# A change to a kernel

A Trainium2 kernel in raw Bass. Each change is traced through the code before it is run; then its result is given, and at the end why.

## The inputs

The reference program's inputs, by name, type and shape:

~~~text
x: float32 [6250, 128]
src: int32 [200000]
dst: int32 [200000]
L0_gnn_w: float32 [256, 128]
L0_gnn_a: float32 [128, 1]
L1_gnn_W: float32 [128, 128]
L1_gnn_A_left: float32 [4, 32, 1]
L1_gnn_A_right: float32 [4, 32, 1]
L1_gnn_residual_projection: float32 [128, 128]
~~~

## The kernel

This version passes the check below. Parts that the changes do not touch are left out, as marked.

~~~python
from contextlib import ExitStack
import concourse.bass as bass
from concourse import mybir
F32 = mybir.dt.float32
BF16 = mybir.dt.bfloat16
I32 = mybir.dt.int32
U32 = mybir.dt.uint32
ALU = mybir.AluOpType
ACT = mybir.ActivationFunctionType
AX = mybir.AxisListType
RMAX = bass.bass_isa.ReduceOp.max
P = 128
C = 128
# ... lines 14 to 55 left out
NBK = 49
PAIRS = 25
SCORE_COLS = 32
GX = 7
# ... lines 60 to 78 left out
def bin_windows(nc, k, PQ, rows, wide_rows, src_rows, X, x, src, dst, e0):
    NB, RING, E = NBK, 3, dst.shape[0]
    LANE_G, BLK_G, SUB_B, SUB_T, SPREADS = 8, 7, 7, 6, 4
    HALF, LATE = W_T // 2, 8
    EARLY = W_T - LATE
    SAME, FIRST, SECOND = 37 * W_T, FIRST_WINDOWS, 4
    F32R = mybir.dt.float32r
    with Stage(nc) as ctx:
        def sb(name, shape, dt=F32):
            return ctx.enter_context(nc.sbuf_tensor(f"bin_{name}", shape, dt))
# ... lines 89 to 124 left out
        with nc.Block() as block:
# ... lines 126 to 151 left out
            def _(dve):
# ... lines 153 to 166 left out
                def find(n):
                    if n >= RING:
                        dve.wait_ge(s["base"], n - RING + 1)
                        dve.wait_ge(s["payload"], n - RING + 1)
# ... lines 171 to 193 left out
                def sum_rank(n):
# ... lines 195 to 198 left out
                    nc.vector.tensor_reduce(rank_sum[:, n % 2, :], rank_ps, AX.X, ALU.add).then_inc(s["rank_summed"], 1)
# ... lines 200 to 237 left out
            def _(pe):
# ... lines 239 to 245 left out
                def rank(n):
# ... lines 247 to 258 left out
                    halves = eq.rearrange("p (h x) -> p h x", h=2)
# ... lines 260 to 295 left out
                def project(n):
                    pe.wait_ge(s["x_in_sbuf"], n + 1)
                    if n >= 2:
                        pe.wait_ge(s["low"], n - 1)
                    nc.tensor.matmul(prod[:, n % 2, 0:2 * C], xt[:, n % 2, :], k.w0, start=True, stop=False, skip_group_check=True
                                     ).then_inc(s["product"], 1)
                def take_off(n):
                    if n == 0:
                        pe.wait_ge(s["const"], 1)
                    pe.wait_ge(s["high"], n + 1)
# ... lines 306 to 322 left out
            def _(act):
                def spread_key(n):
# ... lines 325 to 335 left out
                    nc.scalar.copy(key_b, k.key[:, n, :].unsqueeze(2).to_broadcast([P, W_T, HALF])).then_inc(s["key_spread"], 1)
                def take_base(n):
# ... lines 338 to 340 left out
                    nc.scalar.copy(base_sum[:], base_ps).then_inc(s["base_summed"], 1)
# ... lines 342 to 348 left out
                def place_late(n):
# ... lines 350 to 352 left out
                    nc.scalar.activation(lanes[:, EARLY:W_T], far[:], ACT.Relu, scale=-1.0, bias=k.one_col[:]).then_inc(s["late_lanes"], 1)
# ... lines 354 to 359 left out
                def take_raw(n):
# ... lines 361 to 366 left out
                    nc.scalar.copy(raw[:, n % 2, :], slots_ps).then_inc(s["raw"], 1)
                def take_bytes(n):
# ... lines 369 to 372 left out
                    nc.scalar.copy(as_bytes[0:2 * NB, n % 2, :], turned).then_inc(s["bytes"], 1)
                def take_x(n):
# ... lines 375 to 377 left out
                    nc.scalar.copy(xt[:, n % 2, :], xps).then_inc(s["x_in_sbuf"], 1)
                def take_high(n):
                    act.wait_ge(s["product"], n + 1)
                    nc.scalar.copy(PQ[:, n, 0, :], prod[:, n % 2, 0:2 * C]).then_inc(s["high"], 1)
                def take_low(n):
                    act.wait_ge(s["rest"], n + 1)
                    nc.scalar.copy(PQ[:, n, 1, :], prod[:, n % 2, 0:2 * C]).then_inc(s["low"], 1)
# ... lines 385 to 409 left out
def score_edges(nc, k, PQ, rows, e0, den_out, flag, edges):
    NB, PER = NBK, 13
    R = PAIRS * PER
    HOTS, EARLY, RING, LANES = 3, 3, 4, 3
# ... lines 414 to 421 left out
    with Stage(nc) as ctx:
        def sb(name, shape, dt=F32):
            return ctx.enter_context(nc.sbuf_tensor(f"sc_{name}", shape, dt))
# ... lines 425 to 434 left out
        hot = sb("onehot", [P, HOTS, 4, 2, 2, P], F32R)
# ... lines 436 to 438 left out
        lane_pairs = sb("lane_pairs", [P, 2, 2, NB, 2], BF16)
# ... lines 440 to 444 left out
        halves = (slice(0, PAIRS), slice(PAIRS, NB))
# ... lines 446 to 486 left out
        with nc.Block() as block:
            @block.sync
            def _(sp):
                for pair in range(PAIRS):
# ... lines 491 to 493 left out
                    for j in range(2 if pair == 0 else 0, 6):
                        if pair >= 1 or j >= 2:
                            used = last_group_step(pair, j - 2) if j >= 2 else last_group_step(pair - 1, j + 4)
                            sp.wait_ge(s["hot"], used + 1)
                            sp.wait_ge(s["away"], late_steps(used + 1))
                        load_score_rows(sp, k, rows, pair, j, 8, got[:, j % 2], loaded[j % 2])
                    if pair >= 1:
                        sp.wait_ge(s["hot"], last_group_step(pair - 1, 6) + 1)
                    load_score_rows(sp, k, rows, pair, 6, 1, last_got[:], last_loaded)
            @block.vector
            def _(dve):
                ch = Chain(dve, s["chain"])
                def make(r):
# ... lines 507 to 511 left out
                    nc.vector.tensor_scalar(hot[:, r % HOTS, 0:early, :, 0:nw, :], bytes_of(r)[:, 0:early, :, 0:nw, :],
                                            k.part1[:, 0:1], None, ALU.is_equal).then_inc(s["hot"], 1)
# ... lines 514 to 520 left out
                def take_rest(pair):
                    n0, nw = 2 * pair, (2 if pair < PAIRS - 1 else 1)
                    dve.wait_ge(s["part_high"], pair + 1)
                    if pair >= 1:
                        dve.wait_ge(s["part_middle"], pair)
                        dve.wait_ge(s["parts"], pair)
                    nc.vector.tensor_tensor(rest[:, 0:nw], e0[:, n0:n0 + nw, 0:NB], ep[:, pair % 2, 0:nw, :, 0], ALU.subtract
                                            ).then_inc(s["part_rest"], 1)
                def take_low(pair):
                    nw = 2 if pair < PAIRS - 1 else 1
                    dve.wait_ge(s["part_middle"], pair + 1)
                    nc.vector.tensor_tensor(ep[:, pair % 2, 0:nw, :, 2], rest[:, 0:nw], ep[:, pair % 2, 0:nw, :, 1], ALU.subtract
                                            ).then_inc(s["parts"], 1)
                def lane_hot(pair, i):
                    c = pair * DEN + i
                    o, b0 = den_items(pair)[i]
                    if c >= LANES:
                        dve.wait_ge(s["added"], c - LANES + 1)
                    if i == 0:
                        dve.wait_ge(s["staged"], pair + 1)
                    compare_lanes(nc, k, ohs[:, c % LANES], lane_pairs[:, pair % 2, o, b0:b0 + GX, :]).then_inc(s["lane_hot"], 1)
# ... lines 542 to 559 left out
                for r in range(LAST):
# ... lines 561 to 575 left out
                    for pair in due("low", r):
                        take_low(pair)
# ... lines 578 to 581 left out
                nc.vector.tensor_reduce(den_out[:, 0:NB], nps[:, 0:3 * NB].rearrange("p (i q) -> p i q", q=3), AX.X, ALU.add)
            @block.tensor
            def _(pe):
                def gather(r):
                    pair, step, b0, w, nw = of(r)
                    pe.wait_ge(s["hot"], r + 1)
# ... lines 588 to 590 left out
                    for u in range(0, w, 2):
# ... lines 592 to 594 left out
                        for b in range(u, u + v):
                            for q in range(2):
                                nc.tensor.matmul(z[:, b, 0:nw, :], PQ[:, b0 + b, q, 0:C], hot[:, r % HOTS, b, 0, 0:nw, :],
                                                 start=(b == u and q == 0), stop=False)
                        for n in range(nw):
                            for q in range(2):
                                ins = nc.tensor.matmul(z[:, u:u + v, n, :], PQ[:, 2 * pair + n, q, C:2 * C], hot[:, r % HOTS, u:u + v, 1, n, :],
                                                       start=False, stop=(n == nw - 1 and q == 1))
                    ins.then_inc(s["z"], 1)
                def dot(pair, j):
# ... lines 605 to 607 left out
                    for q in range(4 if j < 6 else 1):
                        zu = zl[:, (steps_of(pair) + 2 * j + q // 2) % RING, q % 2 * 512:(q % 2 + 1) * 512].rearrange("p (b n l) -> p b n l", n=2, l=P)
# ... lines 610 to 621 left out
                def add(pair, i):
# ... lines 623 to 627 left out
                    for b in range(GX):
                        at = 3 * (b0 + b)
                        ins = nc.tensor.matmul(nps[:, at:at + 3], ohs[:, c % LANES, b, :], ep[:, pair % 2, o, b0 + b, :],
                                               start=False, stop=False, skip_group_check=True)
                    ins.then_inc(s["added"], 1)
                pe.wait_ge(s["const"], 1)
                for r in range(LAST + 1):
# ... lines 635 to 643 left out
                    pair, step = divmod(r - 2, PER)
# ... lines 645 to 652 left out
            def _(act):
                def make(r):
# ... lines 655 to 664 left out
                    nc.scalar.activation(hot[:, r % HOTS, EARLY, :, 0:nw, :], away[:, :, 0:nw, :], ACT.Relu,
                                         bias=k.one_col[:, 0:1], scale=-1.0).then_inc(s["late_hot"], 1)
                def positive(r):
                    pair, step, b0, w, nw = of(r)
                    act.wait_ge(s["z"], r + 1)
                    if r >= RING:
                        of_pair, of_step = divmod(r - RING, PER)
                        act.wait_ge(s["dotted"], group_of(of_pair, of_step // 2) + 1)
                    z = zps[:, r % 2].rearrange("p (b n l) -> p b n l", n=2, l=P)[:, 0:w, 0:nw, :]
                    y = zl[:, r % RING].rearrange("p (b n l) -> p b n l", n=2, l=P)[:, 0:w, 0:nw, :]
                    nc.scalar.activation(y, z, ACT.Relu, scale=1.0 - ALPHA).then_inc(s["positive"], 1)
                def keep(pair):
# ... lines 677 to 679 left out
                    nc.scalar.copy(dots[:], dps[:, pair % 2, :]).then_inc(s["kept"], 1)
                def exponent(pair):
                    act.wait_ge(s["turned"], pair + 1)
                    for o in range(2 if pair < PAIRS - 1 else 1):
                        t = tps[:].rearrange("p (u o) r -> p u o r", o=2)
                        for u in range(2):
                            nc.scalar.activation(
                                e0[:, 2 * pair + o, u:48:2].rearrange("p (j q) -> p j q", q=4),
                                t[:, u, o, :].rearrange("p (q j) -> p j q", j=SCORE_COLS)[:, 0:6, :], ACT.Exp)
                        ins = nc.scalar.activation(e0[:, 2 * pair + o, 48:49], t[:, 0, o, 6:7], ACT.Exp)
                    ins.then_inc(s["exp"], 1)
                def take_high(pair):
                    n0, nw = 2 * pair, (2 if pair < PAIRS - 1 else 1)
                    act.wait_ge(s["exp"], pair + 1)
                    if pair >= 2:
                        act.wait_ge(s["added"], (pair - 1) * DEN)
                    nc.scalar.copy(ep[:, pair % 2, 0:nw, :, 0], e0[:, n0:n0 + nw, 0:NB]).then_inc(s["part_high"], 1)
                def take_middle(pair):
                    nw = 2 if pair < PAIRS - 1 else 1
                    act.wait_ge(s["part_rest"], pair + 1)
                    nc.scalar.copy(ep[:, pair % 2, 0:nw, :, 1], rest[:, 0:nw]).then_inc(s["part_middle"], 1)
                def stage(pair):
# ... lines 702 to 704 left out
                    nc.scalar.copy(lane_pairs[:, pair % 2, 0:nw], k.SL[:, 0, 2 * pair:2 * pair + nw, 0:NB].unsqueeze(3)
                                   .to_broadcast([P, nw, NB, 2])).then_inc(s["staged"], 1)
                act.wait_ge(s["const"], 1)
                make(0)
                for r in range(LAST):
                    if r + 1 < R and of(r + 1)[3] > EARLY:
                        make(r + 1)
                    if 1 <= r <= R:
                        positive(r - 1)
                    for pair in due("keep", r):
                        keep(pair)
                    for pair in due("exponent", r):
                        exponent(pair)
                    for pair in due("stage", r):
                        stage(pair)
                    for pair in due("high", r):
                        take_high(pair)
                    for pair in due("middle", r):
                        take_middle(pair)
def compare_lanes(nc, k, out, lanes):
    pairs = [P, GX, P // 2, 2]
    return nc.vector.tensor_tensor(out.rearrange("p i (u v) -> p i u v", v=2),
                                   k.iota_b[:].rearrange("p (u v) -> p u v", v=2).unsqueeze(1).to_broadcast(pairs),
                                   lanes.unsqueeze(2).to_broadcast(pairs), ALU.is_equal)
# ... lines 729 to 735 stand in the diff
        def sb(name, shape, dt=F32):
            return ctx.enter_context(nc.sbuf_tensor(f"l0_{name}", shape, dt))
        def ps(name, shape, dt=F32):
# ... lines 739 to 752 stand in the diff
        def chunk(c):
            return slice(c * GX, (c + 1) * GX)
        def wait_scaled(eng, c):
            late = len([i for i in BY_SCALAR if i <= c])
            if c in BY_SCALAR:
                eng.wait_ge(s["scaled_late"], late)
            else:
                eng.wait_ge(s["scaled"], c + 1 - late)
        with nc.Block() as block:
            @block.sync
            def _(sp):
                for u in range(R):
                    n, g = divmod(u, PER)
                    if u >= LOADS:
                        sp.wait_ge(s["hot"], u - LOADS + 1)
                    sp.dma_start(got[:, u % LOADS], src_rows[n, g * GX:(g + 1) * GX].rearrange("b l -> (b l)").partition_broadcast(P)
                                 ).then_inc(loaded[u % LOADS], 16)
            @block.vector
            def _(dve):
                ch = Chain(dve, s["chain"])
                def scale(c):
                    nc.vector.tensor_tensor(xs[:, chunk(c), :], X[:, chunk(c), :],
                                            rden[:, chunk(c)].unsqueeze(2).to_broadcast([P, GX, C]), ALU.mult).then_inc(s["scaled"], 1)
                def part_rest(c):
                    wait_scaled(dve, c)
                    dve.wait_ge(s["part_high"], c + 1)
                    nc.vector.tensor_tensor(xs[:, chunk(c), :], xs[:, chunk(c), :], parts[:, chunk(c), 0, :], ALU.subtract
                                            ).then_inc(s["part_rest"], 1)
                def part_low(c):
                    dve.wait_ge(s["part_middle"], c + 1)
                    nc.vector.tensor_tensor(parts[:, chunk(c), 2, :], xs[:, chunk(c), :], parts[:, chunk(c), 1, :], ALU.subtract
                                            ).then_inc(s["part_low"], 1)
                def make(u):
                    dve.wait_ge(loaded[u % LOADS], 16 * (u // LOADS + 1))
                    if u >= RING:
                        dve.wait_ge(s["gathered"], u - RING + 1)
                    nc.vector.tensor_scalar(hot[:, u % RING].rearrange("p i l -> p (i l)"), got[:, u % LOADS], k.part1[:, 0:1],
                                            None, ALU.is_equal).then_inc(s["hot"], 1)
                def weigh(t):
                    n, g = divmod(t, PER)
# ... lines 793 to 805 stand in the diff
                def average(n):
                    dve.wait_ge(s["stats"], n + 1)
# ... lines 808 to 824 stand in the diff
                    if c < PER:
                        part_rest(c)
                    if c - 1 < PER:
# ... lines 828 to 859 stand in the diff
                    n, g = divmod(t, PER)
                    pe.wait_ge(s["hot"], t + 1)
                    if n == 0:
# ... lines 863 to 868 stand in the diff
                                                   parts[:, g * GX + i, q, :], start=(q == 0), stop=(q == 2))
# ... lines 870 to 883 stand in the diff
                        gather(t + 2)
                    if t >= 0:
                        add_up(t)
            @block.scalar
            def _(act):
                def scale(c):
                    for b in range(c * GX, (c + 1) * GX):
                        ins = nc.scalar.activation(xs[:, b, :], X[:, b, :], ACT.Copy, scale=rden[:, b:b + 1])
                    ins.then_inc(s["scaled_late"], 1)
                def part_high(c):
                    wait_scaled(act, c)
                    nc.scalar.copy(parts[:, chunk(c), 0, :], xs[:, chunk(c), :]).then_inc(s["part_high"], 1)
# ... lines 896 to 911 stand in the diff
                    nc.scalar.copy(lane_pairs[:, n % 2], k.SL[:, 1, n, 0:NB].unsqueeze(2).to_broadcast([P, NB, 2])
                                   ).then_inc(s["staged"], 1)
                stage(0)
                act.wait_ge(s["chain"], 2)
                part_high(0)
                scale(2)
                part_high(1)
                part_middle(0)
                part_high(2)
                part_middle(1)
                part_high(3)
                part_middle(2)
                for t in range(R):
                    c = t + 4
                    if c < PER:
                        if c in BY_SCALAR:
                            scale(c)
# ... lines 929 to 936 stand in the diff
    return S[:, 10:45, :].rearrange("p b c -> p (b c)").bitcast(BF16).rearrange("p (u a x) -> p u a x", u=AHEAD_1, a=2)
def place_of_rows(k, got, S, u):
    if u < LOADS_1:
        return got[:, u], k.rows_loaded[u], 16
    if u < LOADS_1 + AHEAD_1:
        return rows_ahead(S)[:, u - LOADS_1], k.rows_ahead[u - LOADS_1], 16
    turn, slot = divmod(u - LOADS_1 - AHEAD_1, LOADS_1)
    return got[:, slot], k.rows_loaded[slot], 16 * (turn + 2)
def load_rows(sp, k, got, S, wide_rows, u):
    b, g = divmod(u, NBK // GX)
    to, arrives, _ = place_of_rows(k, got, S, u)
    sp.dma_start(to.rearrange("p a x -> p (a x)"),
                 wide_rows[g, 2 * b:2 * b + 2].rearrange("a i l -> (a i l)").partition_broadcast(P)).then_inc(arrives, 16)
def norm_and_project(nc, k, X, mean_var, hp, R, got, S, wide_rows):
    NB, PER = NBK, 3
    HW, W = C + 2 * HEADS, 2 * C + 2 * HEADS
    G = -(-NB // PER)
    with Stage(nc) as ctx:
        def sb(name, shape, dt=F32):
            return ctx.enter_context(nc.sbuf_tensor(f"np_{name}", shape, dt))
        def ps(name, shape):
            return ctx.enter_context(nc.psum_tensor(f"np_{name}", shape, F32))
        s = {n: ctx.semaphore("np_" + n) for n in (
            "chain", "deviation", "normed", "turned", "turned_in_sbuf", "product", "high", "kept", "rest", "middle", "low")}
# ... lines 961 to 969 left out
        with nc.Block() as block:
# ... lines 971 to 975 left out
            def _(dve):
                ch = Chain(dve, s["chain"])
                def norm(g):
                    for b in range(g * PER, g * PER + count(g)):
                        ins = nc.vector.tensor_scalar(X[:, b, :], X[:, b, :], mean_var[:, b, 0:1], rstd[:, b:b + 1], ALU.subtract, ALU.mult)
                    ins.then_inc(s["normed"], 1)
                def take_rest(g):
                    dve.wait_ge(s["high"], g + 1)
                    if g >= 2:
                        dve.wait_ge(s["low"], g - 1)
                    nc.vector.tensor_tensor(rest[:, g % 2, 0:count(g), :], product(g), hp[:, blocks(g), 0, :], ALU.subtract
                                            ).then_inc(s["rest"], 1)
                def take_low(g):
                    dve.wait_ge(s["middle"], g + 1)
                    nc.vector.tensor_tensor(hp[:, blocks(g), 2, :], rest[:, g % 2, 0:count(g), :], hp[:, blocks(g), 1, :],
                                            ALU.subtract).then_inc(s["low"], 1)
# ... lines 992 to 997 left out
                for g in range(G + 1):
                    if g + 2 < G:
                        norm(g + 2)
                    if g < G:
                        take_rest(g)
                    if g >= 1:
                        take_low(g - 1)
# ... lines 1005 to 1029 left out
            def _(act):
                def take_turned(g):
# ... lines 1032 to 1034 left out
                    nc.scalar.copy(xt[:, g % 2, 0:count(g), :], tps[:, g % 2, 0:count(g) * C].rearrange("p (i c) -> p i c", c=C)
                                   ).then_inc(s["turned_in_sbuf"], 1)
                def take_high(g):
                    act.wait_ge(s["product"], g + 1)
                    nc.scalar.copy(hp[:, blocks(g), 0, :], product(g)).then_inc(s["high"], 1)
                def keep(g):
                    nc.scalar.copy(R[:, blocks(g), :], rps[:, g % 2, 0:count(g) * C].rearrange("p (i c) -> p i c", c=C)
                                   ).then_inc(s["kept"], 1)
                def take_middle(g):
                    act.wait_ge(s["rest"], g + 1)
                    nc.scalar.copy(hp[:, blocks(g), 1, :], rest[:, g % 2, 0:count(g), :]).then_inc(s["middle"], 1)
# ... lines 1046 to 1048 left out
                for g in range(G):
                    if g + 1 < G:
                        take_turned(g + 1)
                    take_high(g)
                    keep(g)
                    take_middle(g)
def layer1(nc, k, hp, got, wide_rows, spare, X, S, den4):
    NB, PER, AHEAD = NBK, NBK // GX, 9
    R = NB * PER
    RING = AHEAD + 2
    CW, HP, FIRST = C + HEADS, 3 * HEADS, 28
    SPLIT, F32R = 3, mybir.dt.float32r
    with Stage(nc) as ctx:
        def sb(name, shape, dt=F32):
            return ctx.enter_context(nc.sbuf_tensor(f"l1_{name}", shape, dt))
        def ps(name, shape, dt=F32):
            return ctx.enter_context(nc.psum_tensor(f"l1_{name}", shape, dt))
        s = {n: ctx.semaphore("l1_" + n) for n in (
            "chain", "const", "hot", "scored", "absent", "first_read", "last_read", "first_lifted", "last_lifted", "top", "all", "negated", "exp", "staged", "lane", "lane_wide", "gathered",
            "messages", "last_message", "weights", "high", "low", "added", "taken", "summed")}
        hot = sb("onehot", [P, RING + 2, GX, P], BF16)
        src_hot, dst_hot = hot[:, 0:2], hot[:, 2:]
        win = sb("lane_pairs", [P, 2, NB, 2], BF16)
# ... lines 1072 to 1074 left out
        lane, lane_wide = sb("lane", [P, 2, GX, P], BF16), sb("lane_wide", [P, 2, GX, P], F32R)
        halves, lows = sb("message_halves", [P, 2, SPLIT, 2, CW], F32R), sb("low_sums", [P, 2, CW])
        msg = spare[:, 0:2 * GX * CW].rearrange("p (h i c) -> p h i c", h=2, c=CW)
        gps = ps("gathered", [P, 2, 1024])
        sps = ps("scores", [P, 2, 512])
        acc = ps("acc", [P, 2, 512])
        with nc.Block() as block:
            @block.sync
            def _(sp):
                for u in range(LOADS_1 + AHEAD_1, R):
                    turn = (u - LOADS_1 - AHEAD_1) // LOADS_1
                    sp.wait_ge(s["hot"], u - LOADS_1 + 1 if turn else u - LOADS_1 - AHEAD_1 + 1)
                    load_rows(sp, k, got, S, wide_rows, u)
            @block.vector
            def _(dve):
                ch = Chain(dve, s["chain"])
                def make(u):
                    rows, arrived, count = place_of_rows(k, got, S, u)
                    dve.wait_ge(arrived, count)
                    if u >= RING:
                        dve.wait_ge(s["gathered"], u - RING + 1)
# ... lines 1096 to 1098 left out
                    nc.vector.tensor_scalar(hot[:, at:to + 1:to - at].rearrange("p a i l -> p a (i l)"), rows,
                                            k.part1[:, 0:1], None, ALU.is_equal).then_inc(s["hot"], 1)
                def take_scores(b, bank, i, j):
                    nc.vector.tensor_reduce(
                        parts[:, i:j, :], sps[:, bank, 0:(j - i) * HP].rearrange("p (i q e) -> p i e q", q=3, e=HEADS),
                        AX.X, ALU.add).then_inc(s["last_read" if bank else "first_read"], 1)
# ... lines 1105 to 1129 left out
                def weigh(t):
                    b, g = divmod(t, PER)
                    dve.wait_ge(s["gathered"], t + 1)
                    if g == 0:
                        dve.wait_ge(s["exp"], b + 1)
                    if t >= 2:
                        dve.wait_ge(s["added"], t - 1)
# ... lines 1137 to 1141 left out
                    ).then_inc(s["messages"], 1)
                def take_low(t):
                    dve.wait_ge(s["high"], t + 1)
                    nc.vector.tensor_tensor(halves[:, t % 2, :, 1, :], msg[:, t % 2, 0:SPLIT, :], halves[:, t % 2, :, 0, :],
                                            ALU.subtract).then_inc(s["low"], 1)
                def find_lanes(t):
                    b, g = divmod(t, PER)
                    dve.wait_ge(s["staged"], b + 1)
                    if t >= 2:
                        dve.wait_ge(s["lane_wide"], t - 1)
                    compare_lanes(nc, k, lane[:, t % 2], win[:, b % 2, g * GX:(g + 1) * GX, :]).then_inc(s["lane"], 1)
# ... lines 1153 to 1173 left out
                dve.wait_ge(s["taken"], NB)
# ... lines 1175 to 1177 left out
            def _(pool):
                def add_low(b):
                    pool.wait_ge(s["taken"], b + 1)
                    nc.gpsimd.tensor_tensor(S[:, b, :], S[:, b, :], lows[:, b % 2, 0:C], ALU.add)
                    nc.gpsimd.tensor_tensor(den4[:, b, :], den4[:, b, :], lows[:, b % 2, C:CW], ALU.add).then_inc(s["summed"], 1)
# ... lines 1183 to 1190 left out
            def _(pe):
                def exclude(b, bank, i, j):
                    nc.tensor.matmul(sps[:, bank, 0:(j - i) * HP].rearrange("p (i c) -> p i c", c=HP)[:, :, 0:HEADS], never[:],
                                     absent[:, b % 2, i:j].unsqueeze(2).to_broadcast([P, j - i, HEADS]), start=True, stop=False,
                                     skip_group_check=True)
                def add_scores(u):
# ... lines 1197 to 1206 left out
                    pe.wait_ge(s["hot"], u + 1)
                    for i in range(GX):
# ... lines 1209 to 1211 left out
                        nc.tensor.matmul(o, dst_hot[:, u % RING, i, :], hp[:, n, :, C + HEADS:C + 2 * HEADS], start=False, stop=False,
                                         skip_group_check=True)
# ... lines 1214 to 1216 left out
                def gather(t):
# ... lines 1218 to 1224 left out
                    ins.then_inc(s["gathered"], 1)
                def add_up(t):
                    b, g = divmod(t, PER)
                    pe.wait_ge(s["messages"], t + 1)
                    pe.wait_ge(s["weights"], t + 1)
                    pe.wait_ge(s["lane_wide"], t + 1)
                    if g == 0 and b >= 2:
                        pe.wait_ge(s["taken"], b - 1)
# ... lines 1233 to 1237 left out
                    pe.wait_ge(s["low"], t + 1)
                    for i in range(SPLIT):
                        last = g == PER - 1 and i == SPLIT - 1
                        ins = nc.tensor.matmul(acc[:, b % 2, 0:2 * CW], lane_wide[:, t % 2, i, :],
                                               halves[:, t % 2, i].rearrange("p h c -> p (h c)"), start=False, stop=last,
                                               skip_group_check=True)
                    ins.then_inc(s["added"], 1)
# ... lines 1245 to 1253 left out
            def _(act):
                def stage(b):
                    if b >= 2:
                        act.wait_ge(s["lane"], (b - 1) * PER)
                    nc.scalar.copy(win[:, b % 2], k.SL[:, 0, 0:NB, b].unsqueeze(2).to_broadcast([P, NB, 2])).then_inc(s["staged"], 1)
                def find_absent(b):
                    if b >= 2:
                        act.wait_ge(s["scored"], (b - 1) * PER)
                    nc.scalar.activation(absent[:, b % 2], k.SL[:, 0, 0:NB, b], ACT.Relu, scale=-1.0).then_inc(s["absent"], 1)
                def exponent(b):
# ... lines 1264 to 1266 left out
                    nc.scalar.activation(neg[:, b % 2:b % 2 + 1], k.m_all[:, b:b + 1], ACT.Copy, scale=-1.0).then_inc(s["negated"], 1)
# ... lines 1268 to 1273 left out
                def copy_weights(t):
# ... lines 1275 to 1277 left out
                    if t >= 2:
                        act.wait_ge(s["added"], t - 1)
                    nc.scalar.copy(msg[:, t % 2, :, C:CW], weight[:, b % 2, g * GX:(g + 1) * GX, :]).then_inc(s["weights"], 1)
                def widen(t):
                    act.wait_ge(s["lane"], t + 1)
                    nc.scalar.copy(lane_wide[:, t % 2], lane[:, t % 2]).then_inc(s["lane_wide"], 1)
                def take_high(t):
                    act.wait_ge(s["messages"], t + 1)
                    act.wait_ge(s["weights"], t + 1)
                    nc.scalar.copy(halves[:, t % 2, :, 0, :], msg[:, t % 2, 0:SPLIT, :]).then_inc(s["high"], 1)
# ... lines 1288 to 1294 left out
                def take(b):
                    act.wait_ge(s["added"], (b + 1) * PER)
                    if b >= 2:
                        act.wait_ge(s["summed"], b - 1)
                    nc.scalar.copy(lows[:, b % 2, :], acc[:, b % 2, CW:2 * CW])
                    nc.scalar.copy(S[:, b, :], acc[:, b % 2, 0:C])
                    nc.scalar.copy(den4[:, b, :], acc[:, b % 2, C:CW]).then_inc(s["taken"], 1)
# ... lines 1302 to 1322 left out
class General:
# ... lines 1324 to 1329 left out
        def sb(name, shape, dt=F32):
            return ctx.enter_context(nc.sbuf_tensor(f"{tag}_{name}", shape, dt))
# ... lines 1332 to 1348 left out
    def prepare(self, nc, k, ctx, src, dst):
# ... lines 1350 to 1355 left out
        with nc.Block() as block:
# ... lines 1357 to 1362 left out
            def _(act):
                act.wait_ge(ready, 1)
                for acc in self.accs:
                    act.dma_start(self.blocks(acc), zero[:]).then_inc(zs, 16)
# ... lines 1367 to 1378 left out
def general_project(nc, k, g, name, X, weights, stores):
    width = weights.shape[1]
    tag = f"{g.tag}_{name}"
    with Stage(nc) as ctx:
# ... lines 1383 to 1386 left out
        picked, turned, xt_ok, mul, staged, stored = (pair(n) for n in (
            "picked", "turned_ok", "turned_in_sbuf", "product", "staged", "stored"))
        PER = 16 * len(stores)
        with nc.Block() as block:
# ... lines 1391 to 1398 left out
            def _(pe):
# ... lines 1400 to 1402 left out
                with pe.Fori(0, k.NI // 2) as it:
                    for h in range(2):
# ... lines 1405 to 1408 left out
                        pe.wait_ge(staged[h], it + 1)
# ... lines 1410 to 1412 left out
            def _(act):
                for h in range(2):
                    act.sem_inc(xt_ok[h], 1)
                    act.sem_inc(staged[h], 1)
                with act.Fori(0, k.NI // 2) as it:
                    for h in range(2):
                        act.wait_ge(turned[h], it + 2)
                        act.wait_ge(mul[h], it + 1)
                        nc.scalar.copy(xt[:, h, :], g.bank_a[:, h, 0:C]).then_inc(xt_ok[h], 1)
                        act.wait_ge(mul[h], it + 2)
                        nc.scalar.copy(stage[:, h, :], g.bank_b[:, h, 0:width]).then_inc(staged[h], 1)
                        act.wait_ge(staged[h], it + 2)
# ... lines 1425 to 1427 left out
def general_scores(nc, k, g, tab_a, tab_b, width, combine, steps):
    with Stage(nc) as ctx:
        def pair(n):
            return [ctx.semaphore(f"{g.tag}_score_{n}{h}") for h in range(2)]
        idx_ready, gathered, used = (pair(n) for n in ("indices", "gathered", "used"))
        chain = ctx.semaphore(f"{g.tag}_score_chain")
        PER = 16 * 2 * G
        with nc.Block() as block:
# ... lines 1436 to 1444 left out
            def _(pool):
                with pool.Fori(0, g.ITERS) as it:
                    for h in range(2):
# ... lines 1448 to 1450 left out
                        for q in range(G):
                            for rows, idx, tab in ((g.ga, g.idx_a, tab_a), (g.gb, g.idx_b, tab_b)):
# ... lines 1453 to 1455 left out
                                ).then_inc(gathered[h], 16)
            @block.vector
            def _(dve):
# ... lines 1459 to 1461 left out
                with dve.Fori(0, g.ITERS) as it:
                    ch.enter(it)
                    for h in range(2):
                        dve.wait_ge(gathered[h], (it + 1) * PER)
# ... lines 1466 to 1468 left out
def general_denominators(nc, k, g, weight, heads, prepare_weights, den):
    HI, K = k.NI, 4
    L, W = g.T // (2 * K), heads * HI
    with Stage(nc) as ctx:
        def sb(name, shape, dt=F32):
            return ctx.enter_context(nc.sbuf_tensor(f"{g.tag}_den_{name}", shape, dt))
# ... lines 1475 to 1480 left out
        hot, taken = ([sem(f"{n}{h}") for h in range(2)] for n in ("onehot", "taken"))
        with nc.Block() as block:
# ... lines 1483 to 1486 left out
            def _(dve):
# ... lines 1488 to 1494 left out
                for h in range(2):
                    dve.sem_inc(hot[h], 1)
                with dve.Fori(0, L) as it:
                    ch.enter(it)
                    for h in range(2):
                        t0 = it * (2 * K) + h * K
                        dve.wait_ge(taken[h], it + 1)
                        dve.wait_ge(hot[1 - h], it + h + 1)
# ... lines 1503 to 1513 left out
                        ins.then_inc(hot[h], 1)
# ... lines 1515 to 1518 left out
            def _(pe):
                pe.wait_ge(zeros, 1)
                nc.tensor.matmul(g.bank_c[:, 0:W], k.ones[:], zero[:], start=True, stop=False).then_inc(opened, 1)
                for h in range(2):
                    pe.sem_inc(taken[h], 1)
                with pe.Fori(0, L) as it:
                    for h in range(2):
                        pe.wait_ge(hot[h], it + 2)
# ... lines 1527 to 1529 left out
                        ins.then_inc(taken[h], 1)
                nc.tensor.matmul(g.bank_c[:, 0:W], k.ones[:], zero[:], start=False, stop=True).then_inc(closed, 1)
def general_sums(nc, k, g, table, pick, key, weigh, S, R):
    with Stage(nc) as ctx:
        def sb(name, shape, dt=F32):
            return ctx.enter_context(nc.sbuf_tensor(f"{g.tag}_sum_{name}", shape, dt))
# ... lines 1536 to 1540 left out
        idx_ready, gathered, msg_ready, diag_ready, rows_ready, same_ready, summed, out_ready = (pair(n) for n in (
# ... lines 1542 to 1544 left out
        PER, STEPS = 16 * G, 7
# ... lines 1546 to 1548 left out
        with nc.Block() as block:
            @block.scalar
            def _(act):
                for h in range(2):
                    act.sem_inc(out_ready[h], 1)
                with act.Fori(0, g.ITERS) as it:
# ... lines 1555 to 1558 left out
                    for h in range(2):
                        act.wait_ge(summed[h], it + 2)
                        for c in range(COPIES):
                            act.wait_ge(scattered[c], it * (16 * SPI) + 16)
                        nc.scalar.copy(g.gb[0:EP, h], sums).then_inc(out_ready[h], 1)
            @block.gpsimd
            def _(pool):
                for c in range(COPIES):
                    pool.dma_start(g.accs[c][g.NP:g.NP + P], k.S_zero[:, 0, :]).then_inc(scattered[c], 16)
                with pool.Fori(0, g.ITERS) as it:
                    for h in range(2):
# ... lines 1570 to 1572 left out
                        for q in range(G):
# ... lines 1574 to 1576 left out
                            ).then_inc(gathered[h], 16)
# ... lines 1578 to 1592 left out
            def _(dve):
# ... lines 1594 to 1597 left out
                with dve.Fori(0, g.ITERS) as it:
                    ch.enter(it)
                    for h in range(2):
# ... lines 1601 to 1608 left out
                        dve.wait_ge(summed[1 - h], it + h + 1)
# ... lines 1610 to 1622 left out
                        dve.wait_ge(gathered[h], (it + 1) * PER)
# ... lines 1624 to 1626 left out
            def _(pe):
                for h in range(2):
                    pe.sem_inc(summed[h], 1)
                with pe.Fori(0, g.ITERS) as it:
                    for h in range(2):
# ... lines 1632 to 1644 left out
                        ins.then_inc(summed[h], 1)
        first, others, added = sem("first_loaded"), sem("others_loaded"), sem("added")
        with nc.Block() as block:
            @block.sync
            def _(sp):
                sp.dma_start(S[:], g.blocks(g.accs[0])).then_inc(first, 16)
                for c in range(1, COPIES):
                    if c > 1:
                        sp.wait_ge(added, c - 1)
# ... lines 1654 to 1656 left out
            def _(dve):
                dve.wait_ge(first, 16)
                for c in range(1, COPIES):
                    dve.wait_ge(others, 16 * c)
                    nc.vector.tensor_tensor(S[:], S[:], R[:], ALU.add).then_inc(added, 1)
                    dve.wait_ge(added, c)
# ... lines 1663 to 1697 left out
def general_layer1(nc, k, src, dst, X, S, R, den4):
    with Stage(nc) as ctx:
# ... lines 1700 to 1715 left out
        with nc.Block() as block:
            @block.vector
            def _(dve):
                nc.vector.tensor_reduce(top[0:EP, 0:1], flat, AX.X, ALU.max).then_inc(mx, 1)
# ... lines 1720 to 1750 left out
def load_and_place(nc, k, sb, X, x, src, dst, w0, a0, w1, a_left, a_right, w_res):
    N, E = x.shape[0], dst.shape[0]
# ... lines 1753 to 1762 left out
    with Stage(nc) as ctx:
# ... lines 1764 to 1768 left out
        with nc.Block() as block:
# ... lines 1770 to 1793 left out
            def _(dve):
# ... lines 1795 to 1816 left out
                nc.vector.tensor_reduce(count[0:SAMPLED], less[0:SAMPLED], AX.X, ALU.add).then_inc(s["counted"], 1)
# ... lines 1818 to 1839 left out
                nc.tensor.matmul(wpsum[:, 0:NW], k.ones[0:SAMPLED, :], count[0:SAMPLED, :], start=True, stop=True).then_inc(s["summed"], 1)
# ... lines 1841 to 1847 left out
    NB = k.NI
# ... lines 1849 to 1859 left out
    NB = k.NI
# ... lines 1861 to 1895 left out
def elu_and_norm(nc, k, X, S, R, den4, eps, out):
    NB, PER, BANKS, N = NBK, 4, 8, out.shape[0]
    G = -(-NB // PER)
    BATCHES = ((0, 4), (4, 8), (8, G))
    BY_VECTOR = (10, 11, 12)
    with Stage(nc) as ctx:
        def sb(name, shape, dt=F32):
            return ctx.enter_context(nc.sbuf_tensor(f"fin_{name}", shape, dt))
# ... lines 1904 to 1906 left out
        stats = sb("stats", [P, NB, 6])
# ... lines 1908 to 1925 left out
        with nc.Block() as block:
# ... lines 1927 to 1937 left out
            def _(dve):
# ... lines 1939 to 1945 left out
                    nc.vector.tensor_tensor(flat(S, g), flat(S, g), flat(R, g), ALU.add).then_inc(s["summed"], 1)
# ... lines 1947 to 1950 left out
                def add_input(g):
                    dve.wait_ge(s["elu"], g + 1 - BANKS)
                    nc.vector.tensor_tensor(flat(X, g), flat(X, g), flat(S, g), ALU.add).then_inc(s["added_late"], 1)
                def measure(g):
                    if g < BANKS:
                        dve.wait_ge(s["added"], g + 1)
                    else:
                        dve.wait_ge(s["added_late"], g + 1 - BANKS)
                    for i in range(count(g)):
                        ins = nc.vector.bn_stats(stats[:, g * PER + i, :], before_norm(g, i))
                    ins.then_inc(s["stats"], 1)
# ... lines 1962 to 2038 left out
            def _(act):
# ... lines 2040 to 2053 left out
                def norm(g):
                    for i in range(count(g)):
                        n = g * PER + i
                        ins = nc.scalar.activation(X[:, n, :], before_norm(g, i), ACT.Identity,
                                                   scale=rstd[:, n:n + 1], bias=shift[:, n:n + 1])
# ... lines 2059 to 2074 left out
def gnn_program(nc, x, src, dst, w0, a0, w1, a_left, a_right, w_res, out):
    N, E = x.shape[0], src.shape[0]
# ... lines 2077 to 2080 left out
    with Stage(nc) as ctx:
        def sb(name, shape, dt=F32):
            return ctx.enter_context(nc.sbuf_tensor(name, shape, dt))
        X = sb("X", [P, k.NI, C])
# ... lines 2085 to 2093 left out
        k.stored = [ctx.semaphore(f"rows_stored{h}") for h in range(2)]
# ... lines 2095 to 2102 left out
        e0 = sb("e0", [P, k.NI, k.NI])
# ... lines 2104 to 2126 left out
        S, R, den4 = sb("S", [P, k.NI, C]), sb("R", [P, k.NI, C]), sb("den4", [P, k.NI, HEADS])
# ... lines 2128 to 2163 left out
~~~

## The check

Each version is built for the chip and then run in the instruction-level simulator with its race detector on. The run must end, and the outputs must be finite and agree with the reference within bounds. A version can fail by a data race, a semaphore race, a deadlock, NaN or inf, wrong values, a read of memory that it has not written, or a refusal by the build. The simulator fills memory that was never written with NaN and refuses most reads of bytes that still belong to an earlier tile.

## Change 1, to the kernel above

~~~diff
--- before.py
+++ after.py
@@ -729,7 +729,7 @@
 def layer0_sums(nc, k, parts, xs, den, src_rows, e0, X, S, mean_var):
     NB, PER = NBK, NBK // GX
     R = NB * PER
-    RING, LOADS, KEPT = 4, 5, 3
+    RING, LOADS, KEPT, SPLIT, BY_VECTOR = 4, 5, 3, 5, 2
     BY_SCALAR = (2, 4, 6)
     F32R = mybir.dt.float32r
     with Stage(nc) as ctx:
@@ -739,14 +739,14 @@
             return ctx.enter_context(nc.psum_tensor(f"l0_{name}", shape, dt))
         s = {n: ctx.semaphore("l0_" + n) for n in (
             "chain", "scaled", "scaled_late", "part_high", "part_rest", "part_middle", "part_low",
-            "hot", "staged", "lane", "lane_wide", "gathered", "messages", "high", "low", "added", "taken", "summed", "stats")}
+            "hot", "staged", "lane", "lane_wide", "gathered", "messages", "late_messages", "high", "low", "added", "taken", "summed", "stats")}
         loaded = [ctx.semaphore(f"l0_loaded{h}") for h in range(LOADS)]
         rden = sb("rden", [P, k.NI])
         got = sb("got", [P, LOADS, GX * P], BF16)
         hot = sb("src_onehot", [P, RING, GX, P], BF16)
-        lane, lane_wide = sb("lane", [P, 2, GX, P], BF16), sb("lane_wide", [P, 2, GX, P], F32R)
+        lane, lane_wide = sb("lane", [P, KEPT, GX, P], BF16), sb("lane_wide", [P, KEPT, GX, P], F32R)
         lane_pairs = sb("lane_pairs", [P, 2, NB, 2], BF16)
-        msg, halves = sb("messages", [P, KEPT, GX, C]), sb("message_halves", [P, KEPT, GX, 2, C], F32R)
+        msg, halves = sb("messages", [P, KEPT, GX, C]), sb("message_halves", [P, KEPT, SPLIT, 2, C], F32R)
         stats = sb("stats", [P, 2, 6])
         gps = ps("gathered", [P, 2, 1024])
         acc = ps("acc", [P, 2, 512])
@@ -793,13 +793,19 @@
                     dve.wait_ge(s["gathered"], t + 1)
                     if t >= KEPT:
                         dve.wait_ge(s["low"], t - KEPT + 1)
-                    nc.vector.tensor_tensor(msg[:, t % KEPT], gps[:, t % 2, 0:GX * P].rearrange("p (i c) -> p i c", i=GX),
-                                            e0[:, n, g * GX:(g + 1) * GX].unsqueeze(2).to_broadcast([P, GX, C]), ALU.mult
+                    nc.vector.tensor_tensor(msg[:, t % KEPT, 0:BY_VECTOR], gps[:, t % 2, 0:BY_VECTOR * P].rearrange("p (i c) -> p i c", i=BY_VECTOR),
+                                            e0[:, n, g * GX:g * GX + BY_VECTOR].unsqueeze(2).to_broadcast([P, BY_VECTOR, C]), ALU.mult
                                             ).then_inc(s["messages"], 1)
+                def take_low(t):
+                    dve.wait_ge(s["high"], t + 1)
+                    nc.vector.tensor_tensor(halves[:, t % KEPT, :, 1, :], msg[:, t % KEPT, 0:SPLIT], halves[:, t % KEPT, :, 0, :],
+                                            ALU.subtract).then_inc(s["low"], 1)
                 def take(n):
                     dve.wait_ge(s["added"], (n + 1) * PER)
-                    nc.vector.tensor_reduce(S[:, n, :], acc[:, n % 2, 0:2 * C].rearrange("p (q c) -> p c q", q=2), AX.X, ALU.add
-                                            ).then_inc(s["taken"], 1)
+                    nc.vector.tensor_tensor(X[:, n, :], X[:, n, :], acc[:, n % 2, 0:C], ALU.add).then_inc(s["taken"], 1)
+                def take_rest(n):
+                    dve.wait_ge(s["taken"], n + 1)
+                    nc.vector.tensor_tensor(X[:, n, :], X[:, n, :], acc[:, n % 2, C:2 * C], ALU.add).then_inc(s["summed"], 1)
                 def measure(n):
                     dve.wait_ge(s["summed"], n + 1)
                     nc.vector.bn_stats(stats[:, n % 2, :], X[:, n, :]).then_inc(s["stats"], 1)
@@ -808,17 +814,17 @@
                     nc.vector.bn_aggr(mean_var[:, n, :], stats[:, n % 2, :])
                 def find_lanes(t):
                     n, g = divmod(t, PER)
-                    if t >= 2:
-                        dve.wait_ge(s["lane_wide"], t - 1)
+                    if t >= KEPT:
+                        dve.wait_ge(s["lane_wide"], t - KEPT + 1)
                     if g == 0:
                         dve.wait_ge(s["staged"], n + 1)
-                    compare_lanes(nc, k, lane[:, t % 2], lane_pairs[:, n % 2, g * GX:(g + 1) * GX, :]).then_inc(s["lane"], 1)
+                    compare_lanes(nc, k, lane[:, t % KEPT], lane_pairs[:, n % 2, g * GX:(g + 1) * GX, :]).then_inc(s["lane"], 1)
                 ch.link(nc.vector.tensor_scalar(den, den, 1.1754944e-38, None, ALU.max))
                 ch.link(nc.vector.reciprocal(rden[:], den))
                 scale(0)
                 scale(1)
                 part_rest(0)
-                for t in range(-3, R):
+                for t in range(-3, R + 1):
                     c = t + 4
                     if c + 1 < PER and c + 1 not in BY_SCALAR:
                         scale(c + 1)
@@ -828,32 +834,33 @@
                         part_low(c - 1)
                     if t + 3 < R:
                         make(t + 3)
-                    if t >= 0:
+                    if 0 <= t < R:
                         weigh(t)
-                        find_lanes(t)
+                    if t >= 1:
+                        take_low(t - 1)
+                    if 0 <= t + 1 < R:
+                        find_lanes(t + 1)
+                    if t >= PER and t % PER == 2:
+                        take(t // PER - 1)
                     if t >= PER and t % PER == 3:
-                        take(t // PER - 1)
+                        take_rest(t // PER - 1)
+                    if t >= PER and t % PER == 4:
+                        measure(t // PER - 1)
                     if t >= PER and t % PER == 5:
-                        measure(t // PER - 1)
-                    if t >= PER and t % PER == 6:
                         average(t // PER - 1)
                 take(NB - 1)
+                take_rest(NB - 1)
                 measure(NB - 1)
                 average(NB - 1)
             @block.gpsimd
             def _(pool):
-                def take_low(t):
-                    pool.wait_ge(s["high"], t + 1)
-                    nc.gpsimd.tensor_tensor(halves[:, t % KEPT, :, 1, :], msg[:, t % KEPT], halves[:, t % KEPT, :, 0, :], ALU.subtract
-                                            ).then_inc(s["low"], 1)
-                def add_input(n):
-                    pool.wait_ge(s["taken"], n + 1)
-                    nc.gpsimd.tensor_tensor(X[:, n, :], X[:, n, :], S[:, n, :], ALU.add).then_inc(s["summed"], 1)
+                def widen(t):
+                    pool.wait_ge(s["lane"], t + 1)
+                    if t >= KEPT:
+                        pool.wait_ge(s["added"], t - KEPT + 1)
+                    nc.gpsimd.tensor_copy(lane_wide[:, t % KEPT], lane[:, t % KEPT]).then_inc(s["lane_wide"], 1)
                 for t in range(R):
-                    take_low(t)
-                    if t >= PER and t % PER == 3:
-                        add_input(t // PER - 1)
-                add_input(NB - 1)
+                    widen(t)
             @block.tensor
             def _(pe):
                 def gather(t):
@@ -863,6 +870,7 @@
                         pe.wait_ge(s["part_low"], g + 1)
                     if t >= 2:
                         pe.wait_ge(s["messages"], t - 1)
+                        pe.wait_ge(s["late_messages"], t - 1)
                     for i in range(GX):
                         for q in range(3):
                             ins = nc.tensor.matmul(gps[:, t % 2, i * P:(i + 1) * P], hot[:, t % RING, i, :],
@@ -870,14 +878,19 @@
                     ins.then_inc(s["gathered"], 1)
                 def add_up(t):
                     n, g = divmod(t, PER)
+                    pe.wait_ge(s["late_messages"], t + 1)
                     pe.wait_ge(s["lane_wide"], t + 1)
                     if g == 0 and n >= 2:
-                        pe.wait_ge(s["taken"], n - 1)
+                        pe.wait_ge(s["summed"], n - 1)
+                    for i in range(SPLIT, GX):
+                        nc.tensor.matmul(acc[:, n % 2, 0:C], lane_wide[:, t % KEPT, i, :].bitcast(F32), msg[:, t % KEPT, i, :],
+                                         start=(g == 0 and i == SPLIT), stop=False, skip_group_check=True)
                     pe.wait_ge(s["low"], t + 1)
-                    for i in range(GX):
-                        ins = nc.tensor.matmul(acc[:, n % 2, 0:2 * C], lane_wide[:, t % 2, i, :],
-                                               halves[:, t % KEPT, i].rearrange("p h c -> p (h c)"), start=(g == 0 and i == 0),
-                                               stop=(g == PER - 1 and i == GX - 1))
+                    for i in range(SPLIT):
+                        last = g == PER - 1 and i == SPLIT - 1
+                        ins = nc.tensor.matmul(acc[:, n % 2, 0:2 * C], lane_wide[:, t % KEPT, i, :],
+                                               halves[:, t % KEPT, i].rearrange("p h c -> p (h c)"), start=False, stop=last,
+                                               skip_group_check=True)
                     ins.then_inc(s["added"], 1)
                 for t in range(-2, R):
                     if t + 2 < R:
@@ -896,16 +909,20 @@
                 def part_middle(c):
                     act.wait_ge(s["part_rest"], c + 1)
                     nc.scalar.copy(parts[:, chunk(c), 1, :], xs[:, chunk(c), :]).then_inc(s["part_middle"], 1)
-                def widen(t):
-                    act.wait_ge(s["lane"], t + 1)
-                    if t >= 2:
-                        act.wait_ge(s["added"], t - 1)
-                    nc.scalar.copy(lane_wide[:, t % 2], lane[:, t % 2]).then_inc(s["lane_wide"], 1)
+                def weigh_late(t):
+                    n, g = divmod(t, PER)
+                    act.wait_ge(s["gathered"], t + 1)
+                    if t >= KEPT:
+                        act.wait_ge(s["added"], t - KEPT + 1)
+                    for i in range(BY_VECTOR, GX):
+                        b = g * GX + i
+                        ins = nc.scalar.activation(msg[:, t % KEPT, i, :], gps[:, t % 2, i * P:(i + 1) * P], ACT.Copy,
+                                                   scale=e0[:, n, b:b + 1])
+                    ins.then_inc(s["late_messages"], 1)
                 def take_high(t):
                     act.wait_ge(s["messages"], t + 1)
-                    if t >= KEPT:
-                        act.wait_ge(s["added"], t - KEPT + 1)
-                    nc.scalar.copy(halves[:, t % KEPT, :, 0, :], msg[:, t % KEPT]).then_inc(s["high"], 1)
+                    act.wait_ge(s["late_messages"], t + 1)
+                    nc.scalar.copy(halves[:, t % KEPT, :, 0, :], msg[:, t % KEPT, 0:SPLIT]).then_inc(s["high"], 1)
                 def stage(n):
                     if n >= 2:
                         act.wait_ge(s["lane"], (n - 1) * PER)
@@ -929,8 +946,8 @@
                         part_high(c)
                     if c - 1 < PER:
                         part_middle(c - 1)
+                    weigh_late(t)
                     take_high(t)
-                    widen(t)
                     if t % PER == 3 and t // PER + 1 < NB:
                         stage(t // PER + 1)
 def rows_ahead(S):
~~~

### Trace

1. Hunks in order.
- Constants: SPLIT=5 and BY_VECTOR=2 are added.
- Semaphores and buffers: `late_messages` is new. `lane` and `lane_wide` go from 2 to KEPT=3 slots, and `halves` from GX=7 to 5 blocks.
- Vector: `weigh` covers messages 0:2. `take_low` moves here from gpsimd. `take` and `take_rest` add the two halves of `acc` straight into X. `find_lanes` runs one step ahead with 3 slots, and the loop runs to R+1.
- Gpsimd: only `widen` is left.
- Tensor: `gather` also waits on `late_messages`. `add_up` first adds blocks 5 and 6 as F32, then blocks 0..4 as F32R pairs.
- Scalar: `widen` leaves and `weigh_late` (messages 2..6, from `gps`) arrives; `take_high` covers 0:SPLIT.

2. Space, per partition. `lane` grows by 7·128·2 = 1792 bytes and `lane_wide` by 3584. `halves` falls from 21504 to 15360, a drop of 6144. The net change is -768 bytes, so space is no concern.

3. Start-up: can the engines block each other?
- Scalar at t=0 does `scale(4)`, `part_high(4)`, `part_middle(3)`, then `weigh_late(0)`. `part_middle(3)` needs part_rest 4, which vector issues at t=-1.
- Vector at t=0 does `part_rest(4)` and `part_low(3)`, needing part_high 5 and part_middle 4. Both are issued by scalar before `weigh_late(0)`.
- Vector at t=-1 does `part_low(2)`, which lets `gather(2)` pass part_low 3. `gather(2)` also needs messages 1 and late_messages 1, and both follow `gather(0)`.
- Vector at t=1 needs part_high 6. Scalar reaches it after `take_high(0)`, which needs messages 1, already issued at t=0.

No cycle appears here.

4. A middle trip, t=10 (slot 1, `gps` half 0).
- `weigh(10)` needs gathered 11 and low 8. `take_low(7)` ran in trip 8.
- `weigh_late(10)` needs added 8, meaning `add_up(7)` is complete.
- `add_up(7)` waited for low 8, so `take_high(7)` and `take_low(7)` have also finished with slot 1.
- Vector writes only blocks 0 and 1. Tensor reads only blocks 5 and 6 of `msg`, and those are rewritten only after `added`.
- `take_high(10)` follows `weigh_late(10)` on scalar, so the added wait protects `halves` as well, and it waits for both message semaphores.
- `take_low(10)` waits on high 11.

The slot reuse closes.

5. Lanes. `find_lanes(11)` in trip 10 needs lane_wide 9, from `widen(8)`, which needs added 6, from `add_up(5)`. `add_up(5)` needs low 6, issued in trip 6. Tensor waits `lane_wide` t+1 before its reads, and gpsimd waits `added` before overwriting. `stage(m)` waits lane (m-1)*7, which covers block m-2's readers of the same `lane_pairs` slot. Gpsimd touches SBUF only, so the operands are legal. Nothing is lost with the removed scalar `widen`, whose lane and added waits are restated.

6. Accumulation. The first matmul of a block writes `acc[:, n % 2, 0:C]` with `start=(g == 0 and i == SPLIT)`. Could columns C:2C then pick up the old block? The Trainium skill's PSUM page says such a matmul clears the bits of the whole 2 KiB bank. The first pair matmul with start=False therefore adds in 0:C and overwrites C:2C. Later ones add. `lane_wide` as F32 is 0 or 1, and `msg` is F32, so blocks 5 and 6 need no low half. The values are sound.

7. Reading `acc`. `take(n)` waits added (n+1)*7, and each vector add has one PSUM input. `take_rest` waits `taken`, `measure` waits `summed`, and `average` waits `stats`. `add_up` at block n waits summed n-1, so block n-2's bank has been read in full. During block n tensor writes the other bank.

X[:, n] was read for scaling long before: X[:, 0] first changes in trip 9, and later blocks later still; the `scaled_late` waits cover scalar's chunks.

S is no longer written here. `layer1` writes S in its `take`, and the printed lines show no reader of layer 0's S.

8. The tail. R=343. Trip 343 issues `take_low(342)`, which releases `add_up(342)`. 343 % 7 = 0, so no take fires in it. Block 47 was taken in trip 338, finished in 339, measured in 340 and averaged in 341. Block 48 follows the loop. Counts agree.

9. `gps` now has two readers. Each half has 1024 F32 columns, so two banks of 512.
- Vector reads `gps[:, t % 2, 0:BY_VECTOR * P]`, columns 0..255, in the half's first bank.
- Scalar reads `gps[:, t % 2, i * P:(i + 1) * P]` for i=2..6. Blocks 2 and 3 are columns 256..511, also in the first bank. Blocks 4 to 6 lie in the second.

Is anything ordering the two? `weigh(t)` waits gathered t+1 and an older `low`. `weigh_late(t)` waits the same gathered t+1 and an older `added`. Neither waits on the other's current increment: `messages` t+1 is waited for only in `take_high`, after all five activations, and vector's path to `late_messages` comes through `high` in trip t+1.

At t=0, once gathered is 1, both engines may read columns 0..255 and 256..511 of one bank, over all four quadrants, at once.

The Trainium skill's PSUM page counts this as a collision: a scalar read against a vector read of one bank and quadrant raises the error even at disjoint columns, and readers mostly get wrong data. Before the change vector alone read `gps` here, so the exposure is new. It is open in each of the 343 steps.

10. Is tensor safe against these readers? `gather(t)` waits messages t-1 and late_messages t-1 before writing half t%2, so both have finished. The write side closes; only the reader pair is left.

11. Weighing. Semaphore values, slots, accumulation bits and space all close. The one fault is the unordered pair of vector and scalar reads in `gps`'s first bank, met first at t=0. The bytes are disjoint and both accesses are reads, so a detector that looks only at overlapping bytes with a write would stay silent and the values would come out right. The forecast is a PSUM bank conflict between `weigh` and `weigh_late`, with real doubt about whether a read against a read is reported.

Verdict before the run: it fails with a data race (chance of passing: 47 in 100).

### Result

The version failed with a data race.

~~~text
PsumBankConflict: PSUM bank conflict (core 0): DVE READ(l0_gathered) and the earlier Activation READ(l0_gathered) both use PSUM bank 0, partitions 0-31, and nothing orders them: the earlier instruction is Activation instruction #2279 and engine DVE is only synchronized with Activation instructions through #2277.
Prior Instruction I-42303 : ACT Activation out=[dt.float32@l0_messages_set+384:[[2688, 128], [1, 128]]] in=[dt.float32@l0_gathered_set+384:[[2048, 128], [1, 128]], 0, dt.float32@e0_set+3:[[2500, 128], [1, 1]], 0] func=ActivationFunctionType.Copy 
Current Instruction I-25661 : DVE TensorTensor wait:S[l0_gathered]>=1 out=[dt.float32@l0_messages_set:[[2688, 128], [1, 256]]] in=[dt.float32@l0_gathered_set:[[2048, 128], [1, 256]], dt.float32@e0_set:[[2500, 128], [1, 2], [0, 128]]] op=AluOpType.mult  update:S[l0_messages]++1
~~~

## Trying a fix

Step 9 found this: DVE I-25661 is `weigh(0)` on columns 0..255, and Activation I-42303, offset 384, is block 3 of `weigh_late(0)`, both in bank 0. Each engine needs its own bank; moving the cut to block 4 supplies that without making either reader wait.

~~~diff
--- before.py
+++ after.py
@@ -730,5 +730,5 @@
     NB, PER = NBK, NBK // GX
     R = NB * PER
-    RING, LOADS, KEPT, SPLIT, BY_VECTOR = 4, 5, 3, 5, 2
+    RING, LOADS, KEPT, SPLIT, BY_VECTOR = 4, 5, 3, 5, 4
     BY_SCALAR = (2, 4, 6)
     F32R = mybir.dt.float32r
~~~

Vector now reads columns 0..511, exactly the first bank of a half, and scalar reads 512..895 in the second. Blocks 2 and 3 of `msg` pass to vector, whose `low` wait covers `take_high` and `take_low`; tensor still reads only blocks 5 and 6, written by scalar behind `added`. No wait, count or allocation changes. The remaining risk is a second fault later in the program that the stop at the first step hid. Chance of passing: 88 in 100.

The patched version passed the check.

The run confirms that cutting at block 4 removes the conflict under the check; the patched version was not run on a chip. It cures the fault: the readers use different banks and stay unordered. "Each engine needs its own bank" is too strong, since a wait between the two reads would do too. Scalar keeps three of its five blocks. The printed lines show no other place to mend.

## Why change 1 failed

The deciding rule is on the Trainium skill's PSUM page: two engines in one bank and quadrant at once collide, and two reads are no exception. Before the change these lines needed no order between readers, as `weigh` read all seven blocks on one engine. A run on a chip would be hit too if the reads overlap in time: it ends with an error status, and colliding readers mostly get wrong data (not run on a chip).

The trace in hindsight. Step 9 decided it, and its columns, bank and missing order hold. The doubt in step 11, that a detector "would stay silent" on a read against a read, is settled: the checker reports it.

Step 9's "waited for only in `take_high`" holds for scalar alone. Tensor's `gather(t+2)` also waits for `messages` t+1, which orders neither of the two reads.

Step 7's "the other bank" is meant against block n-1, which vector is then reading; block n writes the bank that block n-2 used. Step 7's view of S rested partly on left-out lines. The patched version passed with the slots, accumulation and tail of steps 4 to 8 as they were, except that vector instead of scalar writes message blocks 2 and 3.

To carry over. When two of TensorE, ScalarE and VectorE use PSUM, map each engine's columns to 512-fp32 banks and require an order, by one wait or a chain of waits, between any two accesses by different engines that share a bank and quadrant, even when both are reads of disjoint columns; or place the split on a bank boundary.
